# A change to a kernel

A Trainium2 kernel in raw Bass. Each change is traced through the code before it is run; then its result is given, and at the end why.

## The inputs

From the reference program:

~~~python
kernel_name = 'mk_conv_seq_d2_conv_nhwc256_r2_77eefb'
~~~

The reference program's inputs, by name, type and shape:

~~~text
x: float32 [2, 128, 128, 128]
L0_conv_n1_g: float32 [128]
L0_conv_n1_b: float32 [128]
L0_conv_n2_g: float32 [128]
L0_conv_n2_b: float32 [128]
L0_conv_w1: float32 [2, 8, 16, 16]
L0_conv_b1: float32 [2, 8, 16]
L0_conv_w2: float32 [2, 8, 16, 16]
L0_conv_b2: float32 [2, 8, 16]
L0_conv_mw1: float32 [128, 512]
L0_conv_mb1: float32 [512]
L0_conv_mw2: float32 [512, 128]
L0_conv_mb2: float32 [128]
L1_conv_n1_g: float32 [128]
L1_conv_n1_b: float32 [128]
L1_conv_n2_g: float32 [128]
L1_conv_n2_b: float32 [128]
L1_conv_w1: float32 [2, 8, 16, 16]
L1_conv_b1: float32 [2, 8, 16]
L1_conv_w2: float32 [2, 8, 16, 16]
L1_conv_b2: float32 [2, 8, 16]
L1_conv_mw1: float32 [128, 512]
L1_conv_mb1: float32 [512]
L1_conv_mw2: float32 [512, 128]
L1_conv_mb2: float32 [128]
~~~

## The kernel

This version passes the check below. Parts that the changes do not touch are left out, as marked.

~~~python
from contextlib import ExitStack
import numpy as np
import concourse.bass as bass
from concourse import mybir
F32 = mybir.dt.float32
F32R = mybir.dt.float32r
I32 = mybir.dt.int32
ALU = mybir.AluOpType
ACT = mybir.ActivationFunctionType
P = 128
IMAGES, LAYERS = 2, 2
H = W = C = 128
HALF = C // 2
BLOCK = 16
BLOCKS = HALF // BLOCK
LATENT = 4 * C
CHUNKS = LATENT // P
KWS = W // 2
ROWS = 4
TILES = H // ROWS
TOK = ROWS * W
GROUP = 4
CGROUPS = C // GROUP
BATCHES = KWS // GROUP
UNITS = 2 * BATCHES + 2
LN_EPS = 1e-5
LAM = 0.01
DC = float(np.sqrt(H * W))
MAGIC = float(0x5F3759DF - 2 ** 22 - 2 ** 30)
STEPS = [(layer, image) for layer in range(LAYERS) for image in range(IMAGES)]
LAG = 2
PRO_ACT = (7, 6, 6, 3)
CONSTS = 7 * P + 2 * BLOCKS
PAIRS = TILES // 2
EVEN = KWS + 1
PB = 8
R_DVE = 8
R_POOL0 = TILES - R_DVE
Z_DVE0 = TILES - sum(PRO_ACT)
SPEC_IN = 16 * 4
RAW_IN = MLP_IN = 16 * 2
Y_CREDIT = 2
def row_of():
    h = np.arange(P)
    h[:HALF], h[HALF] = np.arange(1, HALF + 1), 0
    return h
# ... lines 47 to 70 left out
    def __init__(self, eng, sem):
        self.eng, self.sem, self.base, self.trip, self.n = eng, sem, 0, None, 0
    def add(self, ins):
        ins.then_inc(self.sem, 1)
        self.n += 1
    def settle(self):
        at = self.base + self.n
        self.eng.wait_ge(self.sem, at if self.trip is None else self.trip * self.per + at)
    def enter(self, trip, per, first):
        self.base, self.n, self.trip, self.per = self.base + self.n - first * per, 0, trip, per
    def leave(self, end):
        assert self.n == self.per, self.n
        self.base, self.n, self.trip = self.base + end * self.per, 0, None
def afno(nc, x, consts, params, out):
    ctx = ExitStack()
    with ctx:
        top = [(nc.sbuf_base + 63) // 64 * 64]
        def at(name, shape, offset, dtype=F32):
            return nc.alloc_sbuf_tensor_at(name, shape, dtype, offset=offset)
        def size(shape):
            return int(np.prod(shape[1:])) * 4
        def sb(name, shape, dtype=F32):
            offset = top[0]
            top[0] = (offset + size(shape) + 31) // 32 * 32
            return at(name, shape, offset, dtype)
        def sem(name):
            return ctx.enter_context(nc.semaphore(name))
        resid = sb("resid", [P, H, C])
        zbuf_at = top[0]
        zbuf = sb("zbuf", [P, H, C])
# ... lines 101 to 104 left out
        FW, FH, IH, DE, DO, IDENT, REVERSE = (cst[:, i * P:(i + 1) * P] for i in range(7))
# ... lines 106 to 115 left out
        gain2, beta2, mb1 = columns[:, 0:1], columns[:, 1:2], columns[:, 2:]
        mb1f = sb("mb1f", [P, CHUNKS])
# ... lines 118 to 126 left out
        mw1raw = at("mw1raw", [P, LATENT], xout_at + size([P, ROWS, C]))
# ... lines 128 to 142 left out
        htl = at("htl", [P, 2, TOK], o, F32R); o += size(htl.shape)
        gel = at("gel", [P, 2, CHUNKS, TOK], o); o += size(gel.shape)
        mw1h = at("mw1h", [P, LATENT], o, F32R); o += size(mw1h.shape)
        mw1l = at("mw1l", [P, LATENT], o, F32R); o += size(mw1l.shape)
        mw2 = at("mw2", [P, CHUNKS, C], o); o += size(mw2.shape)
        mb2rep = at("mb2rep", [P, C], o); o += size(mb2rep.shape)
        assert o <= spec_end
# ... lines 150 to 155 left out
        ps = ctx.enter_context(nc.psum_tensor("ps", [P, 8, 512], F32))
        between = nc.dram_tensor("between", [IMAGES, H, W, C], F32).ap()
# ... lines 158 to 161 left out
        st_pro, z_dve, z_act, gz_done, r_done, r_dve = (
            sem(n) for n in ("st_pro", "z_dve", "z_act", "gz_done", "r_done", "r_dve"))
        s1_mm, a_act, a_dve = (sem(n) for n in ("s1_mm", "a_act", "a_dve"))
        s2_mm, m1_mm, m2_mm = sem("s2_mm"), sem("m1_mm"), sem("m2_mm")
        g_out, e_out, u_out, o_out, v_out, y_done = sem("g_out"), sem("e_out"), sem("u_out"), sem("o_out"), sem("v_out"), sem("y_done")
        t_edge, x_mm = sem("t_edge"), sem("x_mm")
        ih_mm, v_act, v_dve = sem("ih_mm"), sem("v_act"), sem("v_dve")
        mlp_w, mlp_b_mm, mlp_b = sem("mlp_w"), sem("mlp_b_mm"), sem("mlp_b")
        iw_mm, h2_done, rs_done = sem("iw_mm"), sem("h2_done"), sem("rs_done")
        hn_done, t_mm, hi_out, lo_out = sem("hn_done"), sem("t_mm"), sem("hi_out"), sem("lo_out")
        f1_mm, gelu_out, f2_mm, y_out, x_out, mb2_done = (
# ... lines 173 to 176 left out
        dve_own = sem("dve_own")
        source = [x[0], x[1], between[0], between[1]]
        target = [between[0], between[1], out[0], out[1]]
        def tile_of(j, r):
            t = 2 * j + r // 2
            return t * -1 + (TILES - 1) if r % 2 else t
        def rows(dram, h0, n):
            return dram[bass.ds(h0, n), :, :].rearrange("h w c -> w h c")
        def transfers(sp, dram, tile, j, r, done, row0, store):
            last = isinstance(j, int) and 4 * j + r == TILES - 1
            h0 = tile_of(j, r) * ROWS + (1 if r % 2 == 0 or last else 0)
            whole = [(rows(dram, h0, ROWS - last), tile[:, 1:] if last else tile, done)]
            if last:
                whole.append((rows(dram, 0, 1), tile[:, 0:1], row0))
            for far, near, signal in whole:
                sp.dma_start(far if store else near, near if store else far).then_inc(signal, 16)
        block = ctx.enter_context(nc.Block())
        def inverse_std(dve, chain, m2, v, y, t):
            chain.add(dve.tensor_scalar(v, m2, -0.5 / C, -0.5 * LN_EPS, ALU.mult, ALU.add))
            chain.settle()
            chain.add(dve.tensor_scalar(y.bitcast(I32), v.bitcast(I32), -0.5, MAGIC, ALU.mult, ALU.add))
            for _ in range(3):
                chain.settle()
                chain.add(dve.tensor_tensor(t, y, y, ALU.mult))
                chain.settle()
                chain.add(dve.tensor_tensor(t, t, v, ALU.mult))
                chain.settle()
                chain.add(dve.scalar_tensor_tensor(y, t, 1.5, y, ALU.add, ALU.mult))
            chain.settle()
        def spectrum_of(n):
            return n if isinstance(n, int) and n < 2 else n - 2
        def place(c):
            return c % HALF, c // HALF
        def evict_a(copy, q, cg, r):
            dst = spec[:, :, :, bass.ds(GROUP * cg, GROUP), q].rearrange("p k r c -> p (k r) c")
            return copy(dst, ps[:, 2 + r].rearrange("p (i k) -> p k i", i=GROUP))
        def evict_v(copy, cg, r):
            return copy(zbuf[:, :, bass.ds(GROUP * cg, GROUP)], ps[:, r].rearrange("p (i h) -> p h i", i=GROUP))
        @block.sync
        def _(sp):
            def load_spectral(layer):
                p = params[layer]
                sp.dma_start(wraw[:, :, :, :, :], p["blocks"]).then_inc(spec_in, 16)
                sp.dma_start(vectors[:, 0:3, :], p["vectors"]).then_inc(spec_in, 16)
                sp.dma_start(b2rep[:, :, :, :], p["b2"].unsqueeze(0).to_broadcast([P, 2, 2, HALF])).then_inc(spec_in, 16)
                sp.dma_start(betarow[0:1, :], p["n1_b"]).then_inc(spec_in, 16)
            def load_gain(layer):
                sp.dma_start(gain1[:, :], params[layer]["n1_g"].to_broadcast([P, C])).then_inc(gain_in, 16)
            def load_raw(layer):
                sp.dma_start(mw1raw[:, :], params[layer]["mw1"]).then_inc(raw_in, 16)
                sp.dma_start(columns[:, :], params[layer]["columns"]).then_inc(raw_in, 16)
            def load_mlp(layer):
                p = params[layer]
                sp.dma_start(mw2[:, :, :], p["mw2"].rearrange("(m k) c -> k m c", m=CHUNKS)).then_inc(mlp_in, 16)
                sp.dma_start(mb2rep[:, :], p["mb2"].to_broadcast([P, C])).then_inc(mlp_in, 16)
            n = PB * ROWS
# ... lines 233 to 235 left out
            sp.dma_start(resid[:, n:2 * n, :], rows(source[0], n + 1, n)).then_inc(x_in[1], 16)
            sp.dma_start(resid[:, HALF, :], source[0][0]).then_inc(row0_in, 16)
            sp.dma_start(resid[:, HALF + 1:3 * n, :], rows(source[0], HALF + 1, n - 1)).then_inc(x_in[2], 16)
            sp.dma_start(resid[:, 3 * n:, :], rows(source[0], 3 * n, n)).then_inc(x_in[3], 16)
            for s, (layer, _) in enumerate(STEPS):
# ... lines 241 to 246 left out
                load_raw(layer)
                sp.wait_ge(ih_mm, CGROUPS * (s + 1))
                load_mlp(layer)
                if not last and STEPS[s + 1][0] != layer:
                    load_gain(layer + 1)
                    load_spectral(layer + 1)
                def load(j, r):
                    sp.wait_ge(r_done, R_POOL0 + TILES * s + 4 * j + r - 3)
                    transfers(sp, source[s + 1], xnext[:, r], j, r, xn_in[r], row0_in, False)
                def store(j, r):
                    sp.wait_ge(x_out, TILES * s + 4 * j + r + 1)
                    transfers(sp, target[s], xout[:, r % 2], j, r, x_st[r % 2], row0_st, True)
                if not last:
                    for r in range(4):
# ... lines 261 to 278 left out
        def _(pe):
            def dc_bias(n):
                pe.wait_ge(spec_built, n + 1)
                if n:
                    pe.wait_ge(y_out, Y_CREDIT + TILES * IMAGES * n)
                for q in range(2):
                    mm = pe.matmul(ps[:, 7, q:q + 1], w1s[0:HALF, 0, q].rearrange("p r c -> p (r c)"),
                                   beta64[0:HALF, q:q + 1], start=(q == 0), stop=True, skip_group_check=True)
                mm.then_inc(dc_mm, 1)
            def dft_w(s):
                pe.wait_ge(z_dve, Z_DVE0 + TILES * s)
                pe.wait_ge(z_act, sum(PRO_ACT))
                for cg in range(CGROUPS):
                    if cg >= 4:
                        pe.wait_ge(a_dve if cg % 2 else a_act, CGROUPS // 2 * s + (cg - 4) // 2 + 1)
                    for i in range(GROUP):
                        mm = pe.matmul(ps[:, 2 + cg % 4, P * i:P * i + P], zbuf[:, :, GROUP * cg + i], FW,
                                       start=True, stop=True)
                    mm.then_inc(s1_mm, 1)
            def dft_h(s, n):
                g, q = spectrum_of(n), n % 2
                b = g // 2
                if g >= 2:
                    pe.wait_ge(g_out, 2 * BATCHES * s + g - 1)
                for i in range(GROUP):
                    mm = pe.matmul(ps[:, q, P * i:P * i + P],
                                   spec[:, GROUP * b + i, :, :, q].rearrange("p r c -> p (r c)"), FH,
                                   start=True, stop=True)
                mm.then_inc(s2_mm, 1)
            def mix1(s, n):
                g, q = spectrum_of(n), n % 2
                alone = n in (2, 3)
                if not alone:
                    pe.wait_ge(g_out, 2 * BATCHES * s + g + 1)
                if n >= 2:
                    pe.wait_ge(u_out, UNITS * s + n - 1)
                def both(dst, src, w_even, w_odd, start):
                    pe.matmul(dst[:, 0:EVEN], w_even, src[:, 0:EVEN], start=start, stop=True, skip_group_check=True)
                    return pe.matmul(dst[:, EVEN:], w_odd, src[:, EVEN:], start=False, stop=True,
                                     skip_group_check=True)
                even, odd = (w1s[:, i, q].rearrange("p r c -> p (r c)") for i in range(2))
                if alone:
                    dst = ps[:, 2 + q, 0:P].rearrange("p (k j) -> p k j", j=1)
                    mm = both(dst, nyq[HALF:P, q].rearrange("p (k j) -> p k j", j=1), odd[HALF:P], even[HALF:P], True)
                else:
                    dst = ps[:, 2 + q].rearrange("p (k j) -> p k j", j=GROUP)
                    src = gsb[:, q]
                    if g >= 2:
                        mm = both(dst, src, even, odd, True)
                    else:
                        both(dst[:, :, 1:], src[:, :, 1:], even, odd, True)
                        both(dst[:, :, 0:1], src[0:HALF, :, 0:1], even[0:HALF], odd[0:HALF], False)
                        mm = pe.matmul(ps[:, 2 + q, 0:1], IDENT, dcbias[:, q:q + 1], start=False, stop=True,
                                       skip_group_check=True)
                mm.then_inc(m1_mm, 1)
            def mix2(s, n):
                q, kws = n % 2, 1 if n in (2, 3) else GROUP
                pe.wait_ge(o_out, UNITS * s + n + 1)
                if n >= 2:
                    pe.wait_ge(v_out, UNITS * s + n - 1)
                src = osb[:, q].rearrange("p k j -> p (k j)")
                for i in range(kws):
                    mm = pe.matmul(ps[:, 4 + q, P * i:P * i + P], src[:, i:i + (P - 1) * kws + 1:kws],
                                   w2s[:, q].rearrange("p r c -> p (r c)"), start=True, stop=True)
                mm.then_inc(m2_mm, 1)
            def filter_(s):
                pe.wait_ge(a_act, CGROUPS // 2 * (s + 1))
                pe.wait_ge(a_dve, CGROUPS // 2 * (s + 1))
                pe.wait_ge(y_out, Y_CREDIT + TILES * s)
                pe.wait_ge(spec_done, 1 + s // IMAGES)
                dft_h(s, 0)
                dft_h(s, 1)
                mix1(s, 0)
                for n in range(UNITS):
                    if 4 <= n + 2 < UNITS:
                        dft_h(s, n + 2)
                    if n + 1 < UNITS:
                        mix1(s, n + 1)
                    mix2(s, n)
                    if n == 5:
                        edges(s)
            def edges(s):
                pe.wait_ge(t_edge, s + 1)
                for i, m in enumerate((REVERSE, IDENT)):
                    mm = pe.matmul(ps[:, 6, 0:2 * C], m, tedge[:, i].rearrange("p k c -> p (k c)"),
                                   start=(i == 0), stop=(i == 1))
                mm.then_inc(x_mm, 1)
            def idft_h(s):
                pe.wait_ge(y_done, (UNITS + 1) * (s + 1))
                for cg in range(CGROUPS):
                    if cg >= 4:
                        pe.wait_ge(v_dve if cg % 2 else v_act, CGROUPS // 2 * s + (cg - 4) // 2 + 1)
                    for i in range(GROUP):
                        ch, q = place(GROUP * cg + i)
                        mm = pe.matmul(ps[:, cg % 4, P * i:P * i + P],
                                       spec[:, :, :, ch, q].rearrange("p k r -> p (k r)"), IH, start=True, stop=True)
                    mm.then_inc(ih_mm, 1)
            def mlp_bias(s):
                pe.wait_ge(raw_in, RAW_IN * (s + 1))
                for m in range(CHUNKS):
                    mm = pe.matmul(ps[:, 7, m:m + 1], mw1raw[:, P * m:P * m + P], beta2[:, 0:1],
                                   start=(m == 0), stop=(m == CHUNKS - 1), skip_group_check=True)
                mm.then_inc(mlp_b_mm, 1)
            def idft_w(s, p):
                pe.wait_ge(h2_done, TILES * s + 2 * p)
                even = zbuf[:, bass.ds(p * ROWS, ROWS), :]
                odd = zbuf[:, bass.ds(p * -ROWS + (H - ROWS), ROWS), :]
                pe.matmul(ps[:, 6], DE, even, start=True, stop=True)
                if isinstance(p, int) and p == PAIRS - 1:
                    pe.matmul(ps[:, 7, C:], DO, odd[:, 1:], start=True, stop=True, skip_group_check=True)
                    mm = pe.matmul(ps[:, 7, 0:C], DE, odd[:, 0], start=False, stop=True, skip_group_check=True)
                else:
                    mm = pe.matmul(ps[:, 7], DO, odd, start=True, stop=True)
                mm.then_inc(iw_mm, 1)
            def turn(s, n, r):
                pe.wait_ge(hn_done, TILES * s + n + 1)
                if not (isinstance(n, int) and n < 2):
                    pe.wait_ge(lo_out, TILES * s + n - 1)
                for i in range(ROWS):
                    mm = pe.transpose(ps[:, 4 + r % 2, P * i:P * i + P], hn[:, r % 2, i, :], IDENT)
                mm.then_inc(t_mm, 1)
            def fc1(s, n, r, m):
                if m == 0:
                    pe.wait_ge(lo_out, TILES * s + n + 1)
                if not (isinstance(n, int) and n == 0 and m < 2):
                    pe.wait_ge(gelu_out, CHUNKS * TILES * s + CHUNKS * n + m - 1)
                h, l = mw1h[:, P * m:P * m + P], mw1l[:, P * m:P * m + P]
                bank = ps[:, 2 + m % 2]
                pe.matmul(bank, h, hth[:, r % 2, :], start=True, stop=False)
                pe.matmul(bank, h, htl[:, r % 2, :], start=False, stop=False)
                pe.matmul(bank, l, hth[:, r % 2, :], start=False, stop=True).then_inc(f1_mm, 1)
            def fc2(s, n, r, m):
                pe.wait_ge(gelu_out, CHUNKS * TILES * s + CHUNKS * n + m + 1)
                if m == 0:
                    pe.wait_ge(y_out, Y_CREDIT + TILES * s + n - 1)
                for i in range(ROWS):
                    mm = pe.matmul(ps[:, r % 2, P * i:P * i + P], gel[:, r % 2, m, P * i:P * i + P], mw2[:, m, :],
                                   start=(m == 0 and i == 0), stop=(m == CHUNKS - 1), skip_group_check=True)
                if m == CHUNKS - 1:
                    mm.then_inc(f2_mm, 1)
            def mlp(s):
                pe.wait_ge(v_act, CGROUPS // 2 * (s + 1))
                pe.wait_ge(v_dve, CGROUPS // 2 * (s + 1))
                pe.wait_ge(mlp_b, s + 1)
                idft_w(s, 0)
                idft_w(s, 1)
                turn(s, 0, 0)
                pe.wait_ge(mlp_w, s + 1)
                for m in range(CHUNKS):
                    fc1(s, 0, 0, m)
                    if m == 1:
                        turn(s, 1, 1)
                pe.wait_ge(mlp_in, MLP_IN * (s + 1))
                def tile(j, r):
                    n = 4 * j + r
                    known = n if isinstance(j, int) else 4
                    for m in range(CHUNKS):
                        if known + 1 < TILES:
                            fc1(s, n + 1, r + 1, m)
                        fc2(s, n, r, m)
                        if m == 0 and r % 2 == 0 and known + 4 < TILES:
                            idft_w(s, 2 * j + r // 2 + 2)
                        if m == 1 and known + 2 < TILES:
                            turn(s, n + 2, r + 2)
                with pe.Fori(0, TILES // 4 - 2) as j:
                    for r in range(4):
                        tile(j, r)
                for n in range(TILES - 8, TILES):
                    tile(n // 4, n % 4)
            pe.wait_ge(cst_in, 16)
            for s in range(len(STEPS)):
                if s % IMAGES == 0:
                    dc_bias(s // IMAGES)
                dft_w(s)
                filter_(s)
                mlp_bias(s)
                idft_h(s)
                mlp(s)
        @block.scalar
        def _(act):
            def a_out(s, q, j, r):
                act.wait_ge(s1_mm, CGROUPS * s + CGROUPS // 2 * q + 4 * j + r + 1)
                evict_a(act.copy, q, 4 * j + r, r).then_inc(a_act, 1)
            def g_copy(s, n, q, first=False):
                act.wait_ge(s2_mm, 2 * BATCHES * s + spectrum_of(n) + 1)
                if first:
                    act.copy(nyq[HALF:P, q], ps[HALF:P, q, 0:P])
                else:
                    act.wait_ge(m1_mm, UNITS * s + n - 1)
                src = ps[:, q].rearrange("p (j k) -> p k j", j=GROUP)
                act.copy(gsb[:, q], src).then_inc(g_out, 1)
            def e_copy(s, n, q, kws=GROUP):
                act.wait_ge(m1_mm, UNITS * s + n + 1)
                dst = usb[:, q].rearrange("p k j -> p (k j)")[:, 0:EVEN * kws]
                act.copy(dst, ps[:, 2 + q, 0:EVEN * kws]).then_inc(e_out, 1)
            def o_relu(s, n, q, kws=GROUP, first=False):
                act.wait_ge(u_out, UNITS * s + n + 1)
                if not first:
                    act.wait_ge(m2_mm, UNITS * s + n - 1)
                dst = osb[:, q].rearrange("p k j -> p (k j)")[:, 0:P * kws]
                src = usb[:, q].rearrange("p k j -> p (k j)")[:, 0:P * kws]
                act.activation(dst, src, ACT.Relu, bias=b1v[:, q:q + 1]).then_inc(o_out, 1)
            def v_out_(s, cg, r):
                act.wait_ge(ih_mm, CGROUPS * s + cg + 1)
                evict_v(act.copy, cg, r).then_inc(v_act, 1)
            def normal(s, j, r, part):
                n = 4 * j + r
                if part == 0:
                    act.wait_ge(rs_done, PAIRS * s + 2 * j + r // 2 + 1)
                    if not (isinstance(j, int) and n < 2):
                        act.wait_ge(t_mm, TILES * s + n - 1)
                for i in (2 * part, 2 * part + 1):
                    row = resid[:, bass.ds(ROWS * tile_of(j, r) + i, 1), :].rearrange("p h c -> p (h c)")
                    ins = act.activation(hn[:, r % 2, i, :], row, ACT.Identity,
                                         bias=shift[:, r // 2, r % 2 * ROWS + i:r % 2 * ROWS + i + 1],
                                         scale=rstd[:, r // 2, r % 2 * ROWS + i:r % 2 * ROWS + i + 1])
                if part:
                    ins.then_inc(hn_done, 1)
            def hi(s, n, r):
                act.wait_ge(t_mm, TILES * s + n + 1)
                act.copy(hth[:, r % 2, :], ps[:, 4 + r % 2]).then_inc(hi_out, 1)
            def y_copy(s, n, r):
                act.wait_ge(f2_mm, TILES * s + n + 1)
                if not (isinstance(n, int) and s == 0 and n < 2):
                    act.wait_ge(x_st[r % 2], 16 * (TILES // 2 * s) + (n - r % 2) * 8)
                if isinstance(n, int) and n == 1:
                    act.wait_ge(mlp_w, s + 1)
                    if s:
                        act.wait_ge(row0_st, 16 * s)
                act.copy(xout[:, r % 2].rearrange("p h c -> p (h c)"), ps[:, r % 2]).then_inc(y_out, 1)
            def gelu(s, n, r, m):
                act.wait_ge(f1_mm, CHUNKS * TILES * s + CHUNKS * n + m + 1)
                if m == 0 and not (isinstance(n, int) and n < 2):
                    act.wait_ge(f2_mm, TILES * s + n - 1)
                act.activation(gel[:, r % 2, m, :], ps[:, 2 + m % 2], ACT.Gelu, bias=mb1f[:, m:m + 1]).then_inc(
                    gelu_out, 1)
            act.dma_start(cst[:, CONSTS - 2 * BLOCKS:], consts[:, CONSTS - 2 * BLOCKS:]).then_inc(mask_in, 16)
            act.dma_start(cst[:, :CONSTS - 2 * BLOCKS], consts[:, :CONSTS - 2 * BLOCKS]).then_inc(cst_in, 16)
            for b in range(TILES // PB):
                act.wait_ge(st_pro, b + 1)
                for t in range(PB - PRO_ACT[b], PB):
                    for i in range(ROWS):
                        h = (PB * b + t) * ROWS + i
                        ins = act.activation(zbuf[:, h, :], resid[:, h, :], ACT.Identity,
                                             bias=pnm[:, h:h + 1], scale=prs[:, h:h + 1])
                    ins.then_inc(z_act, 1)
            for s in range(len(STEPS)):
                if s:
                    act.wait_ge(r_done, R_POOL0 + TILES * s)
                for q in range(2):
                    with act.Fori(0, CGROUPS // 8) as j:
                        for r in (0, 2):
                            a_out(s, q, j, r)
                act.wait_ge(r_done, R_POOL0 + TILES * s)
                act.wait_ge(r_dve, R_DVE)
                g_copy(s, 0, 0, first=True)
                g_copy(s, 1, 1, first=True)
                for q in range(2):
                    e_copy(s, q, q)
                    o_relu(s, q, q, first=True)
                for q in range(2):
                    e_copy(s, 2 + q, q, kws=1)
                    o_relu(s, 2 + q, q, kws=1)
                    if q == 0:
                        g_copy(s, 4, 0)
                def batch(b, last=False):
                    n = 2 * b + 2
                    g_copy(s, n + 1, 1)
                    e_copy(s, n, 0)
                    o_relu(s, n, 0)
                    if not last:
                        g_copy(s, n + 2, 0)
                    e_copy(s, n + 1, 1)
                    o_relu(s, n + 1, 1)
                with act.Fori(1, BATCHES - 1) as b:
                    batch(b)
                batch(BATCHES - 1, last=True)
                with act.Fori(0, CGROUPS // 4) as j:
                    for r in (0, 2):
                        v_out_(s, 4 * j + r, r)
                act.wait_ge(mlp_b, s + 1)
                for n in range(2):
                    for part in range(2):
                        normal(s, 0, n, part)
                    if n == 0:
                        hi(s, 0, 0)
                for m in range(CHUNKS):
                    if m == 2:
                        hi(s, 1, 1)
                    gelu(s, 0, 0, m)
                def tile(j, r):
                    n = 4 * j + r
                    known = n if isinstance(j, int) else 4
                    for m in range(CHUNKS):
                        if m == 1 and known:
                            y_copy(s, n - 1, (r - 1) % 4)
                        if m == 2 and known + 2 < TILES:
                            hi(s, n + 2, (r + 2) % 4)
                        if known + 1 < TILES:
                            gelu(s, n + 1, (r + 1) % 4, m)
                        if m == 0 and known + 2 < TILES:
                            normal(s, j + (r + 2) // 4, (r + 2) % 4, 1)
                        if m == 3 and known + 3 < TILES:
                            normal(s, j + (r + 3) // 4, (r + 3) % 4, 0)
                normal(s, 0, 2, 0)
                for r in range(4):
                    tile(0, r)
                with act.Fori(1, TILES // 4 - 1) as j:
# ... lines 587 to 592 left out
        def _(dve):
            own = Chain(dve, dve_own)
            def build_spectral(n):
                dve.wait_ge(spec_in, SPEC_IN * (n + 1))
                if n:
                    dve.wait_ge(ih_mm, CGROUPS * n * IMAGES)
                re, im = slice(0, HALF), slice(HALF, P)
                jobs = [(w1s[:, 0], wraw[:, 0], [(re, 0, 0, 0), (re, 1, 1, 0), (im, 0, 1, 1), (im, 1, 0, 0)]),
                        (w1s[:, 1], wraw[:, 0], [(re, 0, 1, 0), (re, 1, 0, 1), (im, 0, 0, 0), (im, 1, 1, 0)]),
                        (w2s[:, :], wraw[:, 1], [(re, 0, 0, 0), (re, 1, 1, 0), (im, 0, 1, 1), (im, 1, 0, 0)])]
                for dst, raw, parts in jobs:
                    for part, col, j, sign in parts:
                        for q in range(2):
                            src = raw[part, j, q, :].unsqueeze(1).to_broadcast([HALF, BLOCKS, BLOCK])
                            m = mask[part, sign, :].unsqueeze(2).to_broadcast([HALF, BLOCKS, BLOCK])
                            to = dst[part, q, col, :].rearrange("p (b o) -> p b o", b=BLOCKS)
                            own.add(dve.tensor_tensor(to, src, m, ALU.mult))
                own.settle()
# ... lines 611 to 620 left out
            def bn(buf, row, to):
                for i in range(ROWS - 2, -1, -2):
                    src = buf[:, bass.ds(row + i, 2), :].rearrange("p h c -> p c h")
                    ins = dve.bn_stats(to[:, i:i + 2, :].rearrange("p h k -> p (h k)"), src)
                return ins
# ... lines 626 to 628 left out
            for b in range(TILES // PB):
                dve.wait_ge(x_in[b], 16)
                if b == TILES // PB // 2:
                    dve.wait_ge(row0_in, 16)
                h0 = PB * ROWS * b
                own_rows = slice(h0, h0 + PB * ROWS)
                for t in range(PB):
                    h = h0 + ROWS * t
                    own.add(bn(resid, h, pst[:, h:h + ROWS, :]))
                own.settle()
# ... lines 639 to 643 left out
                for t in range(PB - PRO_ACT[b]):
                    for i in range(ROWS):
                        h = h0 + ROWS * t + i
                        ins = dve.tensor_scalar(zbuf[:, h, :], resid[:, h, :], pst[:, h, 1:2], prs[:, h:h + 1],
                                                ALU.subtract, ALU.mult)
                    ins.then_inc(z_dve, 1)
            def a_out(s, q, j, r):
                dve.wait_ge(s1_mm, CGROUPS * s + CGROUPS // 2 * q + 4 * j + r + 1)
                evict_a(dve.tensor_copy, q, 4 * j + r, r).then_inc(a_dve, 1)
            def residual(t):
                if t == R_POOL0:
                    dve.wait_ge(gain_in, 16)
                    dve.wait_ge(z_dve, Z_DVE0)
                    dve.wait_ge(z_act, sum(PRO_ACT))
                else:
                    dve.wait_ge(r_dve, t - R_POOL0)
                h = slice(ROWS * t, ROWS * t + ROWS)
                g = gain1[:, :].unsqueeze(1).to_broadcast([P, ROWS, C])
                own.add(dve.tensor_tensor(gz0[:, :, :], zbuf[:, h, :], g, ALU.mult))
                own.settle()
                dve.tensor_tensor(resid[:, h, :], resid[:, h, :], gz0[:, :, :], ALU.add).then_inc(r_dve, 1)
            def combine(s, n, q, kws=GROUP):
                dve.wait_ge(e_out, UNITS * s + n + 1)
                odd = ps[:, 2 + q, EVEN * kws:P * kws].rearrange("p (k j) -> p k j", j=kws)
                u = usb[:, q].rearrange("p k j -> p (k j)")[:, 0:P * kws].rearrange("p (k j) -> p k j", j=kws)
                ops = (ALU.add, ALU.subtract) if kws > 1 else (ALU.subtract, ALU.add)
                dve.tensor_tensor(u[:, EVEN:], u[:, 1:KWS], odd, ops[1])
                ins = dve.tensor_tensor(u[:, 1:KWS], u[:, 1:KWS], odd, ops[0])
                ins.then_inc(u_out, 1)
            def shrink(s, n, b, q, kws=GROUP):
                dve.wait_ge(m2_mm, UNITS * s + n + 1)
                bias = b2rep[:, q].rearrange("p r c -> p (r c)").unsqueeze(1).to_broadcast([P, kws, P])
                v = vsb[:, q].rearrange("p j r c -> p j (r c)")[:, 0:kws]
                cl = csb[:, q].rearrange("p j r c -> p j (r c)")[:, 0:kws]
                src = ps[:, 4 + q, 0:P * kws].rearrange("p (j k) -> p j k", j=kws)
                dve.tensor_tensor(v, src, bias, ALU.add).then_inc(v_out, 1)
                dve.wait_ge(v_out, UNITS * s + n + 1)
                own.add(dve.tensor_scalar(cl, v, -LAM, LAM, ALU.max, ALU.min))
                own.settle()
                v, cl = vsb[:, q], csb[:, q]
                if kws == 1 or isinstance(b, int) and b == 0:
                    edge = yedge[:, 0 if kws > 1 else 1, :, :, q]
                    ins = dve.tensor_tensor(edge, v[:, 0], cl[:, 0], ALU.subtract)
                    if kws == 1:
                        ins.then_inc(y_done, 1)
                        return
                    own.add(ins)
                    dst, v, cl = spec[:, 1:GROUP, :, :, q], v[:, 1:], cl[:, 1:]
                else:
                    dst = spec[:, bass.ds(GROUP * b, GROUP), :, :, q]
                dve.tensor_tensor(dst, v, cl, ALU.subtract).then_inc(y_done, 1)
            def edges(s):
                dve.wait_ge(y_done, (UNITS + 1) * s + 4)
                own.settle()
                shift = yedge[0:1, 0, 0].rearrange("p c q -> p q c")
                own.add(dve.tensor_tensor(shift, shift, betarow[0:1, :].rearrange("p (q c) -> p q c", q=2), ALU.add))
                own.settle()
                for i, op in enumerate((ALU.add, ALU.subtract)):
                    ins = dve.tensor_tensor(tedge[:, i], yedge[:, :, 0].rearrange("p k c q -> p k (c q)"),
                                            yedge[:, :, 1].rearrange("p k c q -> p k (c q)"), op)
                ins.then_inc(t_edge, 1)
            def edges_out(s):
                dve.wait_ge(x_mm, s + 1)
                dve.tensor_scalar(spec[:, 0].rearrange("p r c q -> p (r c q)"), ps[:, 6, 0:2 * C], 0.5, None,
                                  ALU.mult).then_inc(y_done, 1)
            def v_out_(s, cg, r):
                dve.wait_ge(ih_mm, CGROUPS * s + cg + 1)
                evict_v(dve.tensor_copy, cg, r).then_inc(v_dve, 1)
            def split_weights(s):
                dve.wait_ge(raw_in, RAW_IN * (s + 1))
                own.add(dve.tensor_scalar(mw1h[:, :], mw1raw[:, :], gain2[:, 0:1], None, ALU.mult))
                own.settle()
                dve.scalar_tensor_tensor(mw1l[:, :], mw1raw[:, :], gain2[:, 0:1], mw1h[:, :].bitcast(F32),
                                         ALU.mult, ALU.subtract).then_inc(mlp_w, 1)
            def shift_bias(s):
                dve.wait_ge(mlp_b_mm, s + 1)
                dve.tensor_tensor(mb1f[:, :], ps[:, 7, 0:CHUNKS], mb1[:, :], ALU.add).then_inc(mlp_b, 1)
            def rows_of(buf, j, r, n=ROWS, i=0):
                return buf[:, bass.ds(ROWS * tile_of(j, r) + i, n), :].rearrange("p h c -> p (h c)")
            def h2(s, i, h):
                dve.wait_ge(iw_mm, PAIRS * s + 2 * i + h + 1)
                last = isinstance(i, int) and 2 * i + h == PAIRS - 1
                top, low = (resid[:, bass.ds(ROWS * tile_of(i, 2 * h + e), ROWS), :] for e in range(2))
                even = ps[:, 6].rearrange("p (h c) -> p h c", h=ROWS)
                odd = ps[:, 7].rearrange("p (h c) -> p h c", h=ROWS)
                own.add(dve.tensor_tensor(top, even, top, ALU.add))
                if last:
                    dve.tensor_tensor(low[:, 0:1], odd[:, 0:1], low[:, 0:1], ALU.add)
                    own.add(dve.tensor_tensor(low[:, 1:], even[:, 2::-1], low[:, 1:], ALU.add))
                    own.settle()
                    dve.tensor_tensor(top[:, 0:3], odd[:, :0:-1], top[:, 0:3], ALU.add)
                    ins = dve.tensor_tensor(low[:, 1:], low[:, 1:], odd[:, 1:], ALU.subtract)
                else:
                    own.add(dve.tensor_tensor(low, even[:, ::-1], low, ALU.add))
                    own.settle()
                    dve.tensor_tensor(top, odd[:, ::-1], top, ALU.add)
                    ins = dve.tensor_tensor(low, low, odd, ALU.subtract)
                ins.then_inc(h2_done, 2)
            def lower(s, n, r):
                dve.wait_ge(hi_out, TILES * s + n + 1)
                dve.tensor_tensor(htl[:, r % 2, :], ps[:, 4 + r % 2], hth[:, r % 2, :].bitcast(F32),
                                  ALU.subtract).then_inc(lo_out, 1)
            def z_new(i, h, e):
                for k in range(ROWS):
                    row = 2 * ROWS + e * ROWS + k
                    ins = dve.tensor_scalar(rows_of(zbuf, i, 2 * h + e, 1, k), xnext[:, 2 * h + e, k, :],
                                            stats[:, h, row, 1:2], rstd[:, h, row:row + 1],
                                            ALU.subtract, ALU.mult)
                ins.then_inc(z_dve, 1)
            for s in range(len(STEPS)):
# ... lines 754 to 756 left out
                for q in range(2):
                    if s == 0:
                        for j in range(CGROUPS // 8):
                            for r in (1, 3):
                                a_out(s, q, j, r)
                            residual(R_POOL0 + q * CGROUPS // 8 + j)
                    else:
                        with dve.Fori(0, CGROUPS // 8) as j:
                            for r in (1, 3):
                                a_out(s, q, j, r)
                combine(s, 0, 0)
                combine(s, 1, 1)
                shrink(s, 0, 0, 0)
                combine(s, 2, 0, kws=1)
                shrink(s, 1, 0, 1)
                combine(s, 3, 1, kws=1)
                shrink(s, 2, BATCHES, 0, kws=1)
                combine(s, 4, 0)
                shrink(s, 3, BATCHES, 1, kws=1)
                edges(s)
                def batch(b, last=False):
                    for q in range(2):
                        if not (last and q):
                            combine(s, 2 * b + 3 + q, 1 - q)
                        shrink(s, 2 * b + 2 + q, b, q)
                batch(1)
                edges_out(s)
                with dve.Fori(2, BATCHES - 1) as b:
                    own.enter(b, 2, 2)
                    batch(b)
                own.leave(BATCHES - 1)
                batch(BATCHES - 1, last=True)
                shift_bias(s)
                with dve.Fori(0, CGROUPS // 4) as j:
                    for r in (1, 3):
                        v_out_(s, 4 * j + r, r)
                def pair(i, h):
                    q = 2 * i + h
                    known = q if isinstance(i, int) else 4
                    main = known < PAIRS
                    nxt = not last and known >= LAG
                    if main:
                        if known >= 2:
                            dve.wait_ge(hn_done, TILES * s + 2 * q - 2)
                        h2(s, i, h)
                    if 1 <= known <= PAIRS:
                        lower(s, 2 * q - 2, (2 * h - 2) % 4)
                    if main:
                        dve.wait_ge(h2_done, TILES * s + 2 * q + 2)
                        for e in range(2):
                            ins = bn(resid, tile_of(i, 2 * h + e) * ROWS, stats[:, h, e * ROWS:(e + 1) * ROWS, :])
                    if nxt:
                        for e in range(2):
                            dve.wait_ge(xn_in[2 * h + e], 16 * (TILES // 4 * s + i))
                            if isinstance(i, int) and 2 * (q - LAG) + e == TILES - 1:
                                dve.wait_ge(row0_in, 16 * (s + 2))
                            rows_ = slice((2 + e) * ROWS, (3 + e) * ROWS)
                            ins = bn(xnext[:, 2 * h + e], 0, stats[:, h, rows_, :])
                    if main or nxt:
                        own.add(ins)
                        own.settle()
                        a, b = 0 if main else 2 * ROWS, 4 * ROWS if nxt else 2 * ROWS
                        inverse_std(dve, own, stats[:, h, a:b, 2], var[:, a:b], rstd[:, h, a:b], nt0[:, a:b])
                    if main:
                        dve.scalar_tensor_tensor(shift[:, h], stats[:, h, 0:2 * ROWS, 1], -1.0, rstd[:, h, 0:2 * ROWS],
                                                 ALU.mult, ALU.mult).then_inc(rs_done, 1)
                    if nxt:
                        z_new(i - 1, h, 0)
                        z_new(i - 1, h, 1)
                    if 1 <= known <= PAIRS:
                        lower(s, 2 * q - 1, (2 * h - 1) % 4)
                pair(0, 0)
                split_weights(s)
                pair(0, 1)
                with dve.Fori(1, PAIRS // 2 - 1) as i:
                    own.enter(i, 2 * 14, 1)
                    for h in range(2):
                        pair(i, h)
                own.leave(PAIRS // 2 - 1)
                for q in range(PAIRS - 2, PAIRS + LAG):
                    pair(q // 2, q % 2)
                if s + 1 < len(STEPS) and STEPS[s + 1][0] != STEPS[s][0]:
                    build_spectral(STEPS[s + 1][0])
        @block.gpsimd
        def _(pool):
            def scale(h0, tmp):
                z = zbuf[:, h0, :]
                g = gain1[:, :].unsqueeze(1).to_broadcast([P, ROWS, C])
                pool.tensor_tensor(tmp, z, g, ALU.mult).then_inc(gz_done, 1)
            def residual(h0, xtile, tmp):
                pool.tensor_tensor(resid[:, h0, :], xtile, tmp, ALU.add).then_inc(r_done, 1)
            pool.wait_ge(gain_in, 16)
            done = [0, 0]
            for t in range(R_POOL0):
                who = 0 if t % PB < PB - PRO_ACT[t // PB] else 1
                done[who] += 1
                pool.wait_ge((z_dve, z_act)[who], done[who])
                if t >= 2:
                    pool.wait_ge(r_done, t - 1)
                h = slice(ROWS * t, ROWS * t + ROWS)
                scale(h, xout[:, t % 2])
                pool.wait_ge(gz_done, t + 1)
                residual(h, resid[:, h, :], xout[:, t % 2])
            for s in range(len(STEPS)):
# ... lines 861 to 864 left out
                def x_new(s, j, r):
                    n = 4 * j + r
                    pool.wait_ge(y_out, Y_CREDIT + TILES * s + n + 1)
                    pool.wait_ge(mb2_done, TILES * s + n + 1)
                    first = 2 * ROWS * j + r // 2 * ROWS
                    if r % 2:
                        first = first * -1 + (H - ROWS)
                    t = resid[:, bass.ds(first, ROWS), :].rearrange("p h c -> p (h c)")
                    y = xout[:, r % 2].rearrange("p h c -> p (h c)")
                    pool.tensor_tensor(y, y, t, ALU.add).then_inc(x_out, 1)
                def bias(s, j, r):
                    t = resid[:, bass.ds(ROWS * tile_of(j, r), ROWS), :]
                    b = mb2rep[:, :].unsqueeze(1).to_broadcast([P, ROWS, C])
                    pool.tensor_tensor(t, t, b, ALU.add).then_inc(mb2_done, 1)
                def tile(j, r):
                    n = 4 * j + r
                    known = n if isinstance(j, int) else 8
                    nxt = not last
                    main = known < TILES
                    m = n - 4
                    again = nxt and known >= 4
                    if again:
                        h0 = bass.ds(ROWS * tile_of(j - 1, r), ROWS)
                        pool.wait_ge(z_dve, Z_DVE0 + TILES * s + m + 1)
                        pool.wait_ge(r_done, R_POOL0 + TILES * s + m - 1)
                        scale(h0, gz[:, r % 2])
                    if 4 <= known < TILES + 4:
                        x_new(s, j - 1, r)
                    if again:
                        pool.wait_ge(gz_done, R_POOL0 + TILES * s + m + 1)
                        pool.wait_ge(x_out, TILES * s + m + 1)
                    if 2 <= known <= TILES + 1:
                        pool.wait_ge(hn_done, TILES * s + n - 1)
                        bias(s, j + (r - 2) // 4, (r - 2) % 4)
                    if again:
                        residual(h0, xnext[:, r], gz[:, r % 2])
                for n in range(8):
                    tile(n // 4, n % 4)
# ... lines 903 to 908 left out
_PARAMS = ["n1_g", "n1_b", "n2_g", "n2_b", "w1", "b1", "w2", "b2", "mw1", "mb1", "mw2", "mb2"]
def kernel(**inputs):
# ... lines 911 to 916 left out
    def given(name, a):
        a = _np.ascontiguousarray(a)
        arrays[f"in_{name}_dram"] = a
        return nc.dram_tensor(f"in_{name}_dram", a.shape, _mybir.dt.from_np(a.dtype), kind="ExternalInput").ap()
    def laid_out(layer):
        p = {n: _np.asarray(inputs[f"L{layer}_conv_{n}"]) for n in _PARAMS}
        def twice(a):
            return _np.concatenate([a, a], 0)
        def by_row(w):
            return w.reshape(2, 2, HALF, BLOCK).transpose(2, 0, 1, 3)
        b1 = p["b1"].reshape(2, 2, HALF).transpose(0, 2, 1).reshape(P, 2)
        return {
            "blocks": twice(_np.stack([by_row(p["w1"]), by_row(p["w2"])], 1)),
            "vectors": _np.stack([twice(p["n1_g"].reshape(2, HALF).T), twice(p["n1_b"].reshape(2, HALF).T), b1], 1),
            "b2": p["b2"].reshape(2, 2, HALF).transpose(1, 0, 2),
            "n1_b": p["n1_b"][None],
            "n1_g": p["n1_g"][None],
            "mw1": p["mw1"],
            "mw2": p["mw2"],
            "mb2": p["mb2"][None],
            "columns": _np.concatenate([p["n2_g"][:, None], p["n2_b"][:, None], p["mb1"].reshape(CHUNKS, P).T], 1),
        }
    x = given("x", inputs["x"])
    consts = given("consts", dft_constants())
    params = [{n: given(f"L{layer}_{n}", a) for n, a in laid_out(layer).items()} for layer in range(LAYERS)]
    out = nc.dram_tensor("out_0_dram", (IMAGES, H, W, C), _mybir.dt.float32, kind="ExternalOutput").ap()
# ... lines 943 to 946 left out
~~~

## The check

Each version is built for the chip and then run in the instruction-level simulator with its race detector on. The run must end, and the outputs must be finite and agree with the reference within bounds. A version can fail by a data race, a semaphore race, a deadlock, NaN or inf, wrong values, a read of memory that it has not written, or a refusal by the build. The simulator fills memory that was never written with NaN and refuses most reads of bytes that still belong to an earlier tile.

## Change 1, to the kernel above

~~~diff
--- before.py
+++ after.py
@@ -342,12 +342,14 @@
                                    w2s[:, q].rearrange("p r c -> p (r c)"), start=True, stop=True)
                 mm.then_inc(m2_mm, 1)
             def filter_(s):
-                pe.wait_ge(a_act, CGROUPS // 2 * (s + 1))
-                pe.wait_ge(a_dve, CGROUPS // 2 * (s + 1))
+                for a in (a_act, a_dve):
+                    pe.wait_ge(a, CGROUPS // 2 * s + CGROUPS // 4)
                 pe.wait_ge(y_out, Y_CREDIT + TILES * s)
+                dft_h(s, 0)
+                for a in (a_act, a_dve):
+                    pe.wait_ge(a, CGROUPS // 2 * (s + 1))
+                dft_h(s, 1)
                 pe.wait_ge(spec_done, 1 + s // IMAGES)
-                dft_h(s, 0)
-                dft_h(s, 1)
                 mix1(s, 0)
                 for n in range(UNITS):
                     if 4 <= n + 2 < UNITS:
@@ -364,8 +366,10 @@
                                    start=(i == 0), stop=(i == 1))
                 mm.then_inc(x_mm, 1)
             def idft_h(s):
-                pe.wait_ge(y_done, (UNITS + 1) * (s + 1))
+                pe.wait_ge(y_done, (UNITS + 1) * (s + 1) - 1)
                 for cg in range(CGROUPS):
+                    if cg == CGROUPS // 2:
+                        pe.wait_ge(y_done, (UNITS + 1) * (s + 1))
                     if cg >= 4:
                         pe.wait_ge(v_dve if cg % 2 else v_act, CGROUPS // 2 * s + (cg - 4) // 2 + 1)
                     for i in range(GROUP):
@@ -376,7 +380,7 @@
             def mlp_bias(s):
                 pe.wait_ge(raw_in, RAW_IN * (s + 1))
                 for m in range(CHUNKS):
-                    mm = pe.matmul(ps[:, 7, m:m + 1], mw1raw[:, P * m:P * m + P], beta2[:, 0:1],
+                    mm = pe.matmul(ps[:, 5, m:m + 1], mw1raw[:, P * m:P * m + P], beta2[:, 0:1],
                                    start=(m == 0), stop=(m == CHUNKS - 1), skip_group_check=True)
                 mm.then_inc(mlp_b_mm, 1)
             def idft_w(s, p):
@@ -417,16 +421,24 @@
                 if m == CHUNKS - 1:
                     mm.then_inc(f2_mm, 1)
             def mlp(s):
-                pe.wait_ge(v_act, CGROUPS // 2 * (s + 1))
-                pe.wait_ge(v_dve, CGROUPS // 2 * (s + 1))
-                pe.wait_ge(mlp_b, s + 1)
-                idft_w(s, 0)
+                pe.wait_ge(h2_done, TILES * s)
+                for half in range(2):
+                    for v in (v_act, v_dve):
+                        pe.wait_ge(v, CGROUPS // 2 * s + CGROUPS // 4 * (half + 1))
+                    c = slice(HALF * half, HALF * half + HALF)
+                    for bank, m, h0 in ((6, DE, 0), (7, DO, H - ROWS)):
+                        dst = ps[:, bank].rearrange("p (h c) -> p h c", h=ROWS)[:, :, c]
+                        mm = pe.matmul(dst, m, zbuf[:, h0:h0 + ROWS, c], start=(half == 0), stop=True,
+                                       skip_group_check=True)
+                mm.then_inc(iw_mm, 1)
+                mlp_bias(s)
                 idft_w(s, 1)
                 turn(s, 0, 0)
                 pe.wait_ge(mlp_w, s + 1)
                 for m in range(CHUNKS):
                     fc1(s, 0, 0, m)
                     if m == 1:
+                        pe.wait_ge(mlp_b, s + 1)
                         turn(s, 1, 1)
                 pe.wait_ge(mlp_in, MLP_IN * (s + 1))
                 def tile(j, r):
@@ -451,7 +463,6 @@
                     dc_bias(s // IMAGES)
                 dft_w(s)
                 filter_(s)
-                mlp_bias(s)
                 idft_h(s)
                 mlp(s)
         @block.scalar
@@ -553,15 +564,16 @@
                 with act.Fori(1, BATCHES - 1) as b:
                     batch(b)
                 batch(BATCHES - 1, last=True)
+                act.wait_ge(y_done, (UNITS + 1) * (s + 1))
                 with act.Fori(0, CGROUPS // 4) as j:
                     for r in (0, 2):
                         v_out_(s, 4 * j + r, r)
-                act.wait_ge(mlp_b, s + 1)
                 for n in range(2):
                     for part in range(2):
                         normal(s, 0, n, part)
                     if n == 0:
                         hi(s, 0, 0)
+                act.wait_ge(mlp_b, s + 1)
                 for m in range(CHUNKS):
                     if m == 2:
                         hi(s, 1, 1)
@@ -717,7 +729,7 @@
                                          ALU.mult, ALU.subtract).then_inc(mlp_w, 1)
             def shift_bias(s):
                 dve.wait_ge(mlp_b_mm, s + 1)
-                dve.tensor_tensor(mb1f[:, :], ps[:, 7, 0:CHUNKS], mb1[:, :], ALU.add).then_inc(mlp_b, 1)
+                dve.tensor_tensor(mb1f[:, :], ps[:, 5, 0:CHUNKS], mb1[:, :], ALU.add).then_inc(mlp_b, 1)
             def rows_of(buf, j, r, n=ROWS, i=0):
                 return buf[:, bass.ds(ROWS * tile_of(j, r) + i, n), :].rearrange("p h c -> p (h c)")
             def h2(s, i, h):
@@ -786,7 +798,7 @@
                     batch(b)
                 own.leave(BATCHES - 1)
                 batch(BATCHES - 1, last=True)
-                shift_bias(s)
+                dve.wait_ge(y_done, (UNITS + 1) * (s + 1))
                 with dve.Fori(0, CGROUPS // 4) as j:
                     for r in (1, 3):
                         v_out_(s, 4 * j + r, r)
@@ -827,6 +839,7 @@
                         lower(s, 2 * q - 1, (2 * h - 1) % 4)
                 pair(0, 0)
                 split_weights(s)
+                shift_bias(s)
                 pair(0, 1)
                 with dve.Fori(1, PAIRS // 2 - 1) as i:
                     own.enter(i, 2 * 14, 1)
~~~

### Trace

1. Hunks.
- `filter_`: `dft_h(s, 0)` after half of `a_act`/`a_dve`, `dft_h(s, 1)` after all, `spec_done` wait moved behind both. Touches `spec`, banks 0 and 1.
- `idft_h`: starts at `y_done` one short, full count at `cg == 16`. Banks 0 to 3.
- `mlp_bias`: bank 7 becomes bank 5.
- `mlp`: `idft_w(s, 0)` split by channel half into banks 6 and 7, then `mlp_bias`; `mlp_b` wait moved before `turn(s, 1, 1)`.
- Main PE loop: `mlp_bias` call removed.
- ACT: `y_done` wait before `v_out_`; `mlp_b` wait moved before `gelu`.
- DVE: `shift_bias` reads bank 5 and follows `split_weights`; `y_done` wait before `v_out_`.

2. Is `spec[..., 0]` complete at `dft_h(s, 0)`? CGROUPS is 32. ACT runs `a_out` for q = 0 with j = 0..3, r in (0, 2): 8 increments; DVE likewise with r in (1, 3). The new wait is 16s + 8 on each, the end of q = 0. `evict_a` writes `spec[..., q]` and `dft_h(s, 0)` reads `spec[:, 0..3, :, :, 0]`, so the read is covered. The q = 1 evictions write only elements of last index 1 and read banks 2 to 5. The matmul writes bank 0, whose last reader `y_copy` is covered by `y_out >= 2 + 32s`, still ahead of it. That closes the early start.

3. Does `g_copy(s, 0, 0)` come earlier against other users of `gsb`/`nyq`? It stands in ACT's stream after all its `a_out` calls and the `r_done` and `r_dve` waits, which are unchanged. `spec_done` guards built weights; `dft_h` reads only `spec` and `FH`, and `mix1(s, 0)`, the first reader of `w1s` and `dcbias`, still follows the wait. The increment of `spec_done` lies in left-out lines.

4. `y_done` count: UNITS = 34 `shrink` increments plus `edges_out` give 35 per step, all from DVE, whose queue the Trainium skill, PSUM — Partial Sum Buffer, gives as strict FIFO. The last is `shrink(s, 33, 15, 1)`, q = 1. At 35s + 34 all q = 0 writes and `edges_out` are done. `place(c)` gives q = c // 64, so cg 0..15 read q = 0 only; cg 16 is the first with q = 1 and has the full wait. The outstanding shrink reads bank 5, and `idft_h` writes banks 0 to 3. Banks 0 and 1 were read by `g_copy`, awaited by `mix1` through `g_out`; banks 2 and 3 by `e_copy` and `combine`, reached through `o_out` in `mix2(s, 32)` and `mix2(s, 33)`, since `o_relu` waits on `u_out`. No conflict remains here.

5. Early evictions into `zbuf` could hit `vsb`/`csb` if those alias it (allocation left out). Both ACT and DVE now wait for `y_done >= 35(s + 1)` before `v_out_`, so the last shrink is finished. PE at cg = 4 waits on `v_act`, which needs only that shrink, itself needing `m2_mm` already issued: no cycle.

6. `ih_mm >= 32(s + 1)` still releases `load_mlp`; cg 31 follows the full `y_done` wait. Unchanged in meaning.

7. Split `idft_w(s, 0)`. Half 0 waits `v_act`, `v_dve >= 16s + 8`. ACT evicts cg 0, 2, ..., DVE cg 1, 3, ...; eight each cover cg 0..15, channels 0..63. Half 1 waits for 16s + 16. Rows are 0..3 for DE and 124..127 for DO, equal to `even` and `odd` at p = 0. The operand `zbuf[:, h0:h0+4, c]` is [128, 4, 64] and the output a matching 4 × 64 pattern within one bank, 256 columns. Half 0 has `start=True`: by the PSUM page it clears the written-bits of the whole bank on all four quadrants and sets them only on addressed columns. Half 1 with `start=False` meets clear bits on channels 64..127 and overwrites. Both banks are filled fully. The strided output costs only speed by that page. `iw_mm` gets one increment, on the last matmul, and matmuls complete in program order.

8. Earlier readers of banks 6 and 7. Bank 6: `edges_out(s)`, counted in `y_done`, awaited in `idft_h`. Bank 7: `h2` of the step before, `h2_done >= 32s`, the same value `idft_w(s, 0)` used. The `dc_bias` result in bank 7 is read in left-out lines; PE has passed `spec_done` before `mix1(s, 0)`, which consumes `dcbias`. The removed `mlp_b` wait protected bank 7 from the bias reader, which has left that bank.

9. `mlp_bias` into bank 5. The last reader is `shrink(s, 33)` (`v_out`, then `y_done`), awaited at cg 16. It is earlier used by `dft_w` as `2 + cg % 4`, long drained. Columns 0..3: `start` at m = 0 clears the bits, the others overwrite. `raw_in` wait is kept. The next writer of bank 5 is `turn(s, 1, 1)`, now preceded by `pe.wait_ge(mlp_b, s + 1)`. `turn(s, 0, 0)` uses bank 4. DVE reads bank 5 while ACT's `hi(s, 0, 0)` reads bank 4: different banks.

10. Lifetime of `mw1raw`, which sits in `xout[:, 1]`. Its first overwrite is `y_copy` with n = 1, behind `mlp_w` and `f2_mm >= 32s + 2`; those `fc2` matmuls follow `mlp_bias` on PE, so its read is complete. The next step's `load_raw` reloads `columns` (`mb1`, `beta2`, `gain2`) after waits that are left out; `split_weights` already read `gain2` at the neighbouring point, and `shift_bias` precedes every `gelu` through `mlp_b`.

11. `mb1f`: written by `shift_bias(s)` after `mlp_b_mm`; PE had waited on `gelu_out` for the last `gelu` of step s − 1 in `fc2`. Readers: ACT waits `mlp_b` directly before `gelu(s, 0, 0, 0)`. Both directions hold.

12. Deadlock trace, s = 0. PE: halves, `iw_mm` = 1, `mlp_bias`, `mlp_b_mm` = 1 (`raw_in` is issued before SP's `ih_mm` wait). `idft_w(0, 1)` needs `h2_done >= 2`. DVE `pair(0, 0)` needs `iw_mm >= 1`, gives `h2_done` = 2 and `rs_done` = 1; `split_weights` gives `mlp_w`; `shift_bias` gives `mlp_b`. ACT `normal` gives `hn_done` = 1, PE turns, `hi` gives `hi_out` = 1, DVE `pair(0, 1)` runs `h2` (`iw_mm` = 2) and `lower(0, 0, 0)`, releasing `fc1`. `mlp_b` is already 1 at m = 1. Counts per step are unchanged (`iw_mm` 16), so s = 3 behaves alike. `shift_bias` adds nothing to `own`, leaving the `2 * 14` count intact.

13. New thresholds: `a_act`, `a_dve`, `v_act`, `v_dve`, `y_done` each have one incrementing engine, so each value has one meaning. `y_done` at 35s + 34 is met only by `shrink(s, 32)`.

14. No printed line gives a fault. The riskiest new accesses are the early `idft_h` reads beside the last shrink's interleaved q = 1 writes, element-disjoint by `place` and closed at `cg == CGROUPS // 2`, and the reuse of bank 5, closed by the `mlp_b` wait before `turn(s, 1, 1)`. Aliasing in left-out allocations is the residual risk. The version is expected to pass.

Verdict before the run: it passes the check (chance of passing: 80 in 100).

### Result

The version passed the check.

## Why change 1 passed

A near version failed with a data race:

~~~text
RaceCondition: Single-core race (core 0)
WRITE(zbuf_50) without proper synchronization with prior op READ(vsb_73) which is DVE instruction #390, but this WRITE is only synchronized with DVE instructions through #389.
Prior Instruction I-9985 : DVE TensorTensor wait:S[dve_own]>=155 out=[dt.float32@spec_51_set+15361:[[16384, 128], [2, 512]]] in=[dt.float32@vsb_73_set+512:[[1024, 128], [1, 512]], dt.float32@csb_74_set+512:[[1024, 128], [1, 512]]] op=AluOpType.subtract  update:S[y_done]++1
Current Instruction I-9996 : DVE TensorCopy out=[dt.float32@zbuf_50_set:R[DVE_tmp_10003][[16384, 128], [128, 128], [1, 4]]] in=[dt.float32@ps_set+512:[[4096, 128], [1, 128], [128, 4]]]  update:S[v_dve]++1
~~~

From that version to this one:

~~~diff
--- before.py
+++ after.py
@@ -799,4 +799,5 @@
                 own.leave(BATCHES - 1)
                 batch(BATCHES - 1, last=True)
+                dve.wait_ge(y_done, (UNITS + 1) * (s + 1))
                 with dve.Fori(0, CGROUPS // 4) as j:
                     for r in (1, 3):
~~~

The message shows what the printed code does not: `zbuf` and `vsb` overlap. The prior instruction I-9985 reads `vsb` and `csb` at offset 512, the q = 1 half, and increments `y_done`. It matches the closing `dve.tensor_tensor(dst, v, cl, ALU.subtract).then_inc(y_done, 1)` of the last `shrink`, n = 33. I-9996 is DVE's `v_out_` copy into `zbuf`.

In the original, `idft_h` began with the full `y_done` count of 35(s + 1), so `ih_mm` carried the end of that `shrink` to both evicting engines. The change starts `idft_h` at 35(s + 1) − 1. For cg 0 to 15, `ih_mm` then implies only `shrink(s, 32)`, instruction #389 or earlier in the message's count, and not #390. Moving `shift_bias` out left no other DVE compute instruction between the two.

The deciding rule comes from the message: a write such as this copy into `zbuf` must be synchronized with an earlier read of the same bytes, and standing later in DVE's own queue does not count. `dve.wait_ge(y_done, (UNITS + 1) * (s + 1))` before the loop supplies that order; ACT has the same wait.

The Trainium skill, VectorE: DVE Perf Modes, measures stale data for a same-engine read after write. It does not state the write-after-read case, and the effect on a chip is not run.

The trace in hindsight. Step 5 decided it: it suspected that `zbuf` aliases `vsb`/`csb` and closed that with the full `y_done` waits on ACT and DVE. The near version's message confirms the alias with `vsb`.

Step 10 is false in "precedes every `gelu`": `mlp_b` orders `shift_bias(s)` only before the `gelu` calls of step s and of later steps; those of earlier steps precede it. Step 3 is false in calling `mix1(s, 0)` the first reader of `w1s`: at the first step of each layer `dc_bias` reads `w1s` earlier, behind its own `spec_built` wait; `mix1(s, 0)` is the first reader only within `filter_`.

Steps 3, 5, 8 and 10 rested on left-out lines: the `spec_done` increment, the allocations, the reader of the `dc_bias` result in bank 7, and the waits before `load_raw` together with the place of `mw1raw` in `xout[:, 1]`. The pass settles these doubts for the simulator only.

To carry over. When a producer's start wait is loosened in raw Bass, list what downstream engines inherited from it through the producer's semaphore, above all writes into buffers that may alias scratch still being read. Check for an explicit wait even where the earlier reader is on the same engine.
